# A change to a kernel

A Trainium2 kernel in raw Bass. Each change is traced through the code before it is run; then its result is given, and at the end why.

## The inputs

From the reference program:

~~~python
kernel_name = 'mk_seq_preln_d2_jaxref_r4_bf4af1'
~~~

The reference program's inputs, by name, type and shape:

~~~text
L0_attn_x: float32 [8, 512, 256]
L0_attn_W_in: float32 [256, 1024]
L0_attn_conv_k: float32 [4, 256, 512]
L0_attn_conv_b: float32 [512]
L0_attn_W_x: float32 [512, 96]
L0_attn_W_dt: float32 [64, 512]
L0_attn_b_dt: float32 [512]
L0_attn_A_log: float32 [512, 16]
L0_attn_D: float32 [512]
L0_attn_W_out: float32 [512, 256]
L0_ffn_ln1_w: float32 [256]
L0_ffn_ln1_b: float32 [256]
L0_ffn_ln2_w: float32 [256]
L0_ffn_ln2_b: float32 [256]
L0_ffn_conv_w: float32 [256, 1, 3]
L0_ffn_attn_w: float32 [256, 768]
L0_ffn_proj_w: float32 [256, 256]
L0_ffn_router_w: float32 [256, 4]
L0_ffn_expert_wv: float32 [4, 256, 2048]
L0_ffn_expert_proj: float32 [4, 1024, 256]
L1_attn_W_in: float32 [256, 1024]
L1_attn_conv_w: float32 [512, 1, 4]
L1_attn_ln_gamma: float32 [512]
L1_attn_ln_beta: float32 [512]
L1_attn_W_xproj: float32 [512, 33]
L1_attn_A_param: float32 [512, 16]
L1_attn_D: float32 [512]
L1_attn_W_out: float32 [512, 256]
L1_ffn_Wg: float32 [16, 256]
L1_ffn_bias_corr: float32 [16]
L1_ffn_W1: float32 [16, 128, 256]
L1_ffn_W2: float32 [16, 256, 128]
L1_ffn_Ws1: float32 [256, 256]
L1_ffn_Ws2: float32 [256, 256]
~~~

## The kernel

This version passes the check below. Parts that the changes do not touch are left out, as marked.

~~~python
from contextlib import ExitStack
import numpy as np
import concourse.bass as bass
from concourse import mybir
from concourse.alu_op_type import AluOpType as ALU
F32 = mybir.dt.float32
BF16 = mybir.dt.bfloat16
I32 = mybir.dt.int32
ACT = mybir.ActivationFunctionType
AX = mybir.AxisListType
NB = 8
T = 512
# ... lines 13 to 21 left out
    def take(self, shape, dt=F32, parts=128):
        n = int(np.prod(shape))
        w = n if dt == F32 else (n + 1) // 2
        a = self.t[0:parts, self.at:self.at + w]
        self.at += w
        assert self.at <= self.end, (self.at, self.end)
        if dt != F32:
            a = a.bitcast(dt)
        if len(shape) == 2:
            a = a.rearrange("p (a b) -> p a b", b=shape[1])
        elif len(shape) == 3:
            a = a.rearrange("p (a b c) -> p a b c", b=shape[1], c=shape[2])
        return a
class Own:
    def __init__(self, sem):
        self.sem, self.n = sem, 0
    def tick(self):
        self.n += 1
        return self.sem, 1
    def now(self):
        return self.sem, self.n
class Turns:
    def __init__(self, bufs, sems, before=None):
        self.bufs, self.sems, self.n = bufs, sems, len(bufs)
        self.before = before or [0] * len(bufs)
    def buf(self, use):
        return self.bufs[use % self.n]
    def over(self, use):
        return self.sems[use % self.n], 1
    def done(self, use):
        return self.sems[use % self.n], use // self.n + 1 + self.before[use % self.n]
class Landings:
    def __init__(self, sems, before):
        self.sems, self.n, self.before = sems, len(sems), before
    def over(self, use):
        return self.sems[use % self.n], 16
    def done(self, use):
        return self.sems[use % self.n], 16 * (use // self.n + 1) + self.before[use % self.n]
def b3(ap, n, shape):
    return ap.unsqueeze(n).to_broadcast(shape)
class Machine:
    def __init__(self, nc, st, d, out_dram):
        self.nc, self.st, self.d, self.out = nc, st, d, out_dram
        NF = 53248 - 512
        self.Z = st.enter_context(nc.sbuf_tensor("Z", [128, NF], F32))
# ... lines 67 to 72 left out
        self.ident = con.take([128])
# ... lines 74 to 84 left out
        self.posy = con.take([32]).bitcast(I32)
        self.R2 = Arena(self.Z, 8960, 8960 + 8192).take([32, 256])
        self.at, self.kept = None, {0: [], 1: []}
        self.own = {n: Own(self.sem(f"own_{n}")) for n in ("dve", "act", "pool")}
        self.stage = self.sem("stage_done")
        self.con = self.sem("d_con")
        self.setup = self.sem("setup")
        self.x_first, self.x_rest = self.sem("d_x_first"), self.sem("d_x_rest")
# ... lines 93 to 99 stand in the diff
        if self.at is None:
            return self.st.enter_context(self.nc.semaphore(name))
        kept = self.kept[self.at % 2]
        if self.taken == len(kept):
            kept.append(self.st.enter_context(self.nc.semaphore(name)))
        self.taken += 1
        return kept[self.taken - 1]
# ... lines 107 to 110 left out
    def load_con(self, e):
        e.dma_start(self.ident, self.d["ident"]).then_inc(self.con, 16)
# ... lines 113 to 119 left out
        before = self.free_n[at:at + n]
# ... lines 121 to 123 left out
    def landings(self, at, n, uses):
        before = self.land_n[at:at + n]
        for i in range(n):
            self.land_n[at + i] += 16 * len(range(i, uses, n))
        return Landings(self.land[at:at + n], before)
# ... lines 129 to 131 left out
    def clear(self, e, n):
        for sem in self.kept[n % 2]:
            e.sem_clear(sem)
# ... lines 135 to 137 left out
        ins = e.bn_stats(s6[:, i, :], src(i))
# ... lines 139 to 141 left out
        ins = e.bn_aggr(mv[:, i, :], s6[:, i, :])
    return ins
def act_rstd(e, m, own, sb):
    s6, mv, r = sb
    e.activation(r, mv[:, :, 1], ACT.Ln, bias=m.eps5).then_inc(*own.tick())
# ... lines 147 to 151 left out
        ins = e.tensor_scalar(dst(i), src(i), mv[:, i, 0:1], r[:, i:i + 1], ALU.subtract, ALU.mult)
# ... lines 153 to 155 left out
class StageA:
    def __init__(self, m):
        self.m = m
        ar = Arena(m.Z, m.LO, m.HI)
# ... lines 160 to 165 left out
        self.zero = ar.take([4])
        self.sb = take_stats(ar)
        self.nb = ar.take([4])
# ... lines 169 to 184 left out
        self.scr = [m.nc.dram_tensor(f"rows_b{q}", [16, 512], F32, kind="Internal").ap() for q in range(2)]
# ... lines 186 to 194 left out
        self.d_B = [m.sem(f"a_d_B{i}") for i in range(2)]
        self.s = {n: m.sem("a_" + n) for n in (
# ... lines 197 to 206 left out
    def made(self, *step):
        n = self.RINGS[step[0]]
        return self.s[f"made{n}"], self.uses[n][step] + 1
    def over(self, *step):
        n = self.RINGS[step[0]]
        return self.rings[n].done(self.uses[n][step])
# ... lines 213 to 262 left out
    def walk(self, **do):
        for what, *at in self.steps:
            if what in do:
                do[what](*at)
    def sp(self, e):
# ... lines 268 to 281 left out
        def spill(b):
            e.wait_ge(*self.over("mix", b))
# ... lines 284 to 294 left out
        self.walk(spill=spill, fill=fill)
    def pe(self, e):
        m, s, ident = self.m, self.s, self.m.ident
# ... lines 298 to 318 left out
        def bank(*step):
            o, over, before = self.bank(*step)
# ... lines 321 to 391 left out
        self.walk(win=win, tap=tap, flip=flip, lift=lift, conv=conv, mix=mix, side=side, step=step, turn=turn, back=back, proj=proj)
    def act(self, e):
# ... lines 394 to 400 left out
        def tapped(w):
            e.wait_ge(s["taps"], w + 1)
            e.activation(self.conv[:, w, 0, :], m.banks[2 * w], ACT.Copy).then_inc(s["tapped"], 1)
            if w == 3:
                e.wait_ge(s["tapped"], 8)
                for q in self.aa:
                    e.activation(q[:, :, 0], self.zero[:, 0:2], ACT.Copy).then_inc(*own.tick())
        def evac(out, *step, func=ACT.Copy, **kw):
            o, over, before = self.bank(*step)
            e.wait_ge(*self.made(*step))
            e.activation(out, o[0:out.shape[0], :], func, **kw).then_inc(*over)
        def rstd(b):
            e.wait_ge(s["moments"], b + 1)
            act_rstd(e, m, own, self.sb).then_inc(s["rstd"], 1)
        def norm(b):
            s6, mv, r = self.sb
            e.wait_ge(s["nb"], b + 1)
            if b:
                e.wait_ge(*self.made("flip", b - 1, 1))
# ... lines 420 to 423 left out
        def flipped(b, kb):
            if b:
                e.wait_ge(*self.made("conv", b - 1, 3))
                e.wait_ge(*self.made("lift", b - 1, 3))
            evac(self.n_fm[:, kb, 3:515], "flip", b, kb)
        def lifted(b, c):
            if b >= 2:
                e.wait_ge(*self.made("proj", b - 2, 1))
# ... lines 432 to 436 left out
        def silu(b):
            if b < NB:
                e.wait_ge(*self.over("conv", b, 3))
                e.activation(self.u[b % 3], self.u[b % 3], ACT.Silu).then_inc(s["u"], 1)
            if b:
                z = self.zs[(b - 1) % 2]
                e.wait_ge(*self.over("lift", b - 1, 3))
                e.activation(z, z, ACT.Silu).then_inc(s["gate"], 1)
            e.preload_act_table_set(LN_EXP)
        def mixed(b):
            if b:
                e.wait_ge(s["d_scr"], 16 * b)
                e.wait_ge(*self.made("step", b - 1, 3))
                e.wait_ge(*self.made("side", b - 1))
# ... lines 451 to 455 left out
        def soft(b):
            e.wait_ge(*self.over("step", b, 3))
            e.activation(self.de[b % 2], self.de[b % 2], ACT.Ln, bias=m.one).then_inc(s["raw"], 1)
# ... lines 459 to 468 left out
        def turn(k, f):
# ... lines 470 to 475 left out
            else:
                if b >= 2:
                    e.wait_ge(*self.made("back", b - 2, 3))
# ... lines 479 to 481 left out
        self.walk(won=won, tapped=tapped, rstd=rstd, norm=norm, flipped=flipped, lifted=lifted, conved=conved, silu=silu, mixed=mixed,
                  stepped=stepped, soft=soft, drive=drive, turn=turn)
    def dve(self, e):
# ... lines 485 to 489 left out
        e.tensor_copy(m.identb, m.ident).then_inc(m.setup, 1)
# ... lines 491 to 499 left out
        def stats(b):
            if b:
                e.wait_ge(m.x_rest, 16 * (NB - 1))
# ... lines 503 to 505 left out
            dve_stats(e, own, lambda i: m.X[:, 4 * b + i, :], self.sb).then_inc(s["moments"], 1)
        def minus(b):
            s6, mv, r = self.sb
            e.wait_ge(s["rstd"], b + 1)
            e.scalar_tensor_tensor(self.nb, mv[:, :, 0], -1.0, r, ALU.mult, ALU.mult).then_inc(s["nb"], 1)
        def sided(b):
            o, over, before = self.bank("side", b)
            e.wait_ge(*self.made("side", b))
            if b >= 2:
                e.wait_ge(s["yprod"], 32 * (b - 1))
            e.tensor_copy(self.ct[b % 2].rearrange(FLAT), o[:, 0:128]).then_inc(*over)
# ... lines 517 to 524 left out
        def turn(k, f):
# ... lines 526 to 528 left out
            if n == 0:
                e.wait_ge(*self.over("side", b))
                if b >= 2:
                    e.wait_ge(*self.made("back", b - 2, 3))
# ... lines 533 to 536 left out
        def gate(b, c):
            y, over, before = self.bank("back", b, c)
            z = self.zs[b % 2][:, c, :]
            e.wait_ge(*self.made("back", b, c))
# ... lines 541 to 544 left out
            e.tensor_tensor(z, y, z, ALU.mult).then_inc(*over)
        def back_to_x(b, j):
            o, over, before = self.bank("proj", b, j)
            e.wait_ge(*self.made("proj", b, j))
            xx = m.X[:, 4 * b + 2 * j:4 * b + 2 * j + 2, :].rearrange(FLAT)
            e.tensor_tensor(xx, xx, o, ALU.add).then_inc(*over)
        self.walk(won=won, tapped=tapped, stats=stats, minus=minus, sided=sided, clip=clip, recur=recur, turn=turn, gate=gate,
                  back_to_x=back_to_x)
    def pool(self, e):
        m, s = self.m, self.s
        e.memset(self.n_fm[:, :, 0:3], 0.0).then_inc(s["pads"], 1)
        def du(b):
            e.wait_ge(s["delta"], b + 1)
            e.wait_ge(s["u"], b + 1)
            e.tensor_tensor(self.du[b % 2], self.de[b % 2], self.u[b % 3], ALU.mult).then_inc(s["du"], 1)
        def fill(k, f):
            b, n = divmod(k, 16)
            if k % 16 == 0:
                e.wait_ge(s["du"], b + 1)
            e.wait_ge(self.d_B[k % 2], 16 * (k // 2 + 1))
            if k >= 4:
                e.wait_ge(s["turn_a"], 2 * (k - 4) + 2)
            e.tensor_tensor(self.h(k, f), self.du[b % 2][:, 2 * f:2 * f + 2, :],
                            b3(self.Bs[k % 2], 1, [128, 2, 512]), ALU.mult).then_inc(s["hin"], 1)
        def add(k):
            b, n = divmod(k, 16)
            if n == 0:
                return
            e.wait_ge(s["yprod"], 2 * k + 2)
            if n > 1:
                e.wait_ge(s["yadd"], 15 * b + n - 1)
            o = self.acc[b % 2][:, 2:4, :]
            e.tensor_tensor(o, o, self.pr[k % 2], ALU.add).then_inc(s["yadd"], 1)
        self.walk(du=du, fill=fill, add=add)
class Route:
    NE, REG = 4, 33 * 128
    AT = (0, 1, 2, 3, 5, 6, 8, 10, 17, 18, 20, 22, 24, 26)
    PIECES = len(AT)
    def __init__(self, m, ar, stage):
        self.m, self.b, NE = m, stage, self.NE
# ... lines 585 to 621 stand in the diff
            r = uses[step]
            e.wait_ge(*ring.done(r - 2))
            return ring.buf(r)
        def route(b, p):
            if p == 4:
                e.wait_ge(s["nt"], b + 1)
# ... lines 628 to 634 stand in the diff
                    e.wait_ge(*ring.done(uses["route", b, 4, kb]))
                e.wait_ge(s["d_r"], 48)
                o = bank("route", b, 6)
                for i in range(4):
                    for k in range(2):
                        ins = e.matmul(o[:, 4 * i:4 * i + 4], self.h2[b][:, k, i * 128:(i + 1) * 128], self.wr[:, k, :],
                                       start=k == 0, stop=k == 1)
                ins.then_inc(prod, 1)
            elif p == 8:
                o = bank("route", b, 8)
                e.wait_ge(s["ob"], b + 1)
                oh = self.ohb[:, 4 * b:4 * b + 4, :].rearrange(FLAT)
                e.matmul(o[:, 0:16], self.upper, oh, start=True, stop=False)
                e.matmul(o[:, 16:20], self.onesb, oh[:, 12:16], start=False, stop=False)
                e.matmul(o[:, 4:16], self.onesb, oh[:, 0:12], start=False, stop=False)
                for i in range(2, 5):
                    ins = e.matmul(o[:, 4 * i:20], self.onesb, oh[:, 0:20 - 4 * i], start=False, stop=i == 4)
                ins.then_inc(prod, 1)
        return route
    def act_steps(self, e):
        m, s, ring, uses, vec = self.m, self.s, self.b.ring, self.b.uses, self.m.vec
        def route(b, p):
            s6, mv, r = self.sb
            if p == 1:
                e.wait_ge(s["moments"], b + 1)
                act_rstd(e, m, m.own["act"], self.sb).then_inc(s["rstd"], 1)
# ... lines 661 to 674 stand in the diff
                    e.activation(self.h2[b][:, kb, :], ring.buf(u), ACT.Identity, bias=vec["ln2b"][:, kb:kb + 1],
                                 scale=vec["ln2w"][:, kb:kb + 1]).then_inc(*ring.over(u))
# ... lines 677 to 689 stand in the diff
        def route(b, p):
            o, shape = self.oh[:, 4 * b:4 * b + 4, :], [128, 4, 4, 4]
            row, col = lg.unsqueeze(2).to_broadcast(shape), lg.unsqueeze(3).to_broadcast(shape)
            if p == 0:
                if b < NB - 1:
                    e.wait_ge(self.b.s["end"], self.b.end_use["project", b, 1] + 1)
                if b:
                    e.wait_ge(s["nt"], b)
                dve_stats(e, own, lambda i: m.R2[:, 4 * b + i, :], self.sb).then_inc(s["moments"], 1)
            elif p == 2:
                s6, mv, r = self.sb
                e.wait_ge(s["rstd"], b + 1)
                e.scalar_tensor_tensor(self.nb, mv[:, :, 0], -1.0, r, ALU.mult, ALU.mult).then_inc(s["nb"], 1)
            elif p == 7:
                u = uses["route", b, 6]
                e.wait_ge(*self.b.made["route", b, 6])
                e.tensor_copy(lg.rearrange(FLAT), ring.buf(u)[:, 0:16]).then_inc(*ring.over(u))
                e.wait_ge(*ring.done(u))
# ... lines 708 to 719 left out
                e.tensor_copy(self.ohb[:, 4 * b:4 * b + 4, :], o).then_inc(s["ob"], 1)
            elif p == 9:
                u = uses["route", b, 8]
                bk = ring.buf(u)
                e.wait_ge(*self.b.made["route", b, 8])
# ... lines 725 to 730 left out
                e.tensor_tensor(self.run, self.run, bk[:, 16:20], ALU.add).then_inc(*ring.over(u))
                self.run_set = ring.done(u)
                e.wait_ge(*based)
                e.tensor_tensor(a, a, o, ALU.mult).then_inc(*own.tick())
                e.wait_ge(*own.now())
                e.tensor_reduce(self.pos[:, 4 * b:4 * b + 4], a, AX.X, ALU.add).then_inc(*own.tick())
# ... lines 737 to 755 stand in the diff
    QUADS = 4 * NB
    PREP = (
        (-12, ("stats",)), (-11, ("rstd",)), (-10, ("norm",)), (-9, ("stats2",)), (-8, ("rstd2",)), (-6, ("norm2",)),
        (-5, ("flip",)), (-4, ("flipped",)), (-3, ("taps", 0)), (-2, ("taps", 1)), (0, ("heads", 0)),
        (1, ("turned", 0)), (2, ("swap", 0)), (3, ("swapped", 0)), (4, ("high", 0)), (5, ("rest", 0)),
        (6, ("middle", 0), ("heads", 1)), (7, ("low", 0), ("turned", 1)), (8, ("swap", 1)), (9, ("swapped", 1)),
        (10, ("high", 1)), (11, ("rest", 1)), (12, ("middle", 1), ("heads", 2)), (13, ("low", 1), ("turned", 2)),
        (14, ("swap", 2)), (15, ("swapped", 2)), (16, ("high", 2)), (17, ("rest", 2)),
        (18, ("middle", 2), ("heads", 3)), (19, ("low", 2), ("turned", 3)), (20, ("swap", 3)), (21, ("swapped", 3)),
        (22, ("high", 3)), (23, ("rest", 3)), (24, ("middle", 3)), (25, ("low", 3)), (32, ("values", 0)),
        (33, ("valued", 0), ("values", 1)), (34, ("valued", 1)))
    EARLY = -26
    def __init__(self, m):
        self.m = m
        ar = Arena(m.Z, m.MID, m.HI)
# ... lines 771 to 777 left out
        self.hp, self.hc = ar.take([2, 514]), ar.take([2, 512])
# ... lines 779 to 790 left out
        self.ys, self.yf = ar.take([4, 128]), ar.take([2, 512])
        self.ubank, self.tbank = m.banks[0:2], m.banks[2:4]
        self.pvb, self.end = m.banks[4], m.banks[5]
        self.route = Route(m, ar, self)
        self.scr = [m.nc.dram_tensor(f"scr{i}", [128, 3, 512], BF16, kind="Internal").ap() for i in range(6)]
        self.d_scr = [m.sem(f"b_d_scr_{w}") for w in "qk"]
        self.d_stack = [[m.sem(f"b_d_stack{w}{i}") for i in range(3)] for w in "qk"]
        self.s = {n: m.sem("b_" + n) for n in (
            "d_w", "d_sel", "ready", "moments", "rstd", "once", "hn", "prod", "hc", "hi", "sub", "mid", "p3",
            "sc", "max", "rows", "mhi", "mrest", "mmid", "mlow", "st", "exp", "pv", "yq", "yb", "ys", "yt", "yf", "pj",
# ... lines 801 to 803 left out
        for step in self.steps + [("route", NB - 1, p) for p in range(Route.PIECES)]:
# ... lines 805 to 809 left out
        self.ring = m.ring(m.banks[6:8], len(self.uses))
        self.made, n = {}, {True: 0, False: 0}
        for step in self.uses:
            sort = step[0] == "route"
# ... lines 814 to 821 stand in the diff
                self.end_use[step] = len(self.end_use)
    def order(self):
        L, N = self.LAG, self.QUADS
        out = []
        for n in range(self.PREP[0][0] - 40, 10 * (N + L + 2)):
            q, u = divmod(n, 10)
            if n == self.EARLY:
                out.append(("load", 0))
            if q % 2 and u == 0 and q > 0:
                out.append(("load", (q + 1) // 2))
            if 0 <= q < N:
                out.append(("most", q, u))
            if q % 2 == 0 and 0 < q <= N:
                out.extend([("rows", q // 2 - 1)] if u == 0 else [("rowed", q // 2 - 1, u - 1)] if u < 5 else [])
# ... lines 836 to 853 left out
    def walk(self, **do):
        for what, *at in self.steps:
            if what in do:
                do[what](*at)
# ... lines 858 to 869 left out
    def sp(self, e):
# ... lines 871 to 879 left out
        def low(b, j4):
# ... lines 881 to 887 left out
        def load(w):
            if w >= 2 * NB:
                return
            if w >= 3:
                e.wait_ge(s["st"], 20 * (w - 2))
            for which in range(2):
                e.wait_ge(self.d_scr[which], 16 * (w + 1))
                order = (0, 1, 0, 2, 0, 1, 2, 1) if which else (0, 0, 1, 0, 2, 1, 1, 2)
                for row, part in enumerate(order):
# ... lines 897 to 903 stand in the diff
        e.wait_ge(s["ready"], 1)
        def bank(*step):
            r = self.uses[step]
            if r >= 2:
                e.wait_ge(*ring.done(r - 2))
            return ring.buf(r)
        def flip(b):
            e.wait_ge(s["hn"], b + 1)
            for kb in range(2):
                o = bank("flip", b, kb)
                for i in range(4):
                    ins = e.transpose(o[:, i * 128:(i + 1) * 128], self.hn[:, i, kb * 128:(kb + 1) * 128], ident)
                ins.then_inc(s["prod"], 1)
        def heads(b, j4):
            e.wait_ge(s["hc"], b + 2)
# ... lines 919 to 922 left out
            ins.then_inc(s["prod"], 1)
        def swap(b, j4):
            e.wait_ge(*ring.done(self.uses["heads", b, j4]))
            e.matmul(bank("swap", b, j4), self.swap, self.t1[:, 1, :], start=True, stop=True).then_inc(s["prod"], 1)
        def values(b, i2):
# ... lines 928 to 933 left out
            ins.then_inc(s["prod"], 1)
# ... lines 935 to 950 left out
        def rows(g):
# ... lines 952 to 957 left out
            ins.then_inc(s["rows"], 1)
# ... lines 959 to 972 left out
        def pv(q, part):
            b = q // 4
            if part == 0:
                if q % 4 == 0:
                    e.wait_ge(*ring.done(self.uses["values", b, 0]))
                    e.wait_ge(*ring.done(self.uses["values", b, 1]))
# ... lines 979 to 1005 left out
        def project(b, j):
            r = self.end_use["project", b, j]
            e.wait_ge(s["end"], r)
            for i in (2 * j, 2 * j + 1):
                for k in range(2):
                    ins = e.matmul(self.end[:, (i % 2) * 256:(i % 2 + 1) * 256], self.yf[:, k, i * 128:(i + 1) * 128],
                                   self.wp[:, k, :], start=k == 0, stop=k == 1)
            ins.then_inc(s["pj"], 1)
        self.walk(flip=flip, heads=heads, swap=swap, values=values, most=most, rows=rows, weight=weight, pv=pv, back=back,
                  feature=feature, project=project, route=self.route.pe_steps(e))
    def act(self, e):
        m, s, ring, own, vec = self.m, self.s, self.ring, self.m.own["act"], self.m.vec
        e.preload_act_table_set(LN_EXP)
        def rstd(b):
            e.wait_ge(s["moments"], 2 * b + 1)
            act_rstd(e, m, own, self.sb).then_inc(s["rstd"], 1)
        def rstd2(b):
            e.wait_ge(s["moments"], 2 * b + 2)
            act_rstd(e, m, own, self.sb2).then_inc(s["rstd"], 1)
# ... lines 1025 to 1031 stand in the diff
                e.activation(self.hp[:, kb, 2:514], ring.buf(r), ACT.Identity, bias=vec["ln1b"][:, kb:kb + 1],
                             scale=vec["ln1w"][:, kb:kb + 1]).then_inc(*ring.over(r))
        def high(b, j4):
            g = 4 * b + j4
            e.wait_ge(*ring.done(self.uses["swap", b, j4]))
# ... lines 1037 to 1043 left out
        def valued(b, i2):
# ... lines 1045 to 1047 left out
            e.wait_ge(*self.made["values", b, i2])
            e.activation(self.vt[b % 2][:, 2 * i2:2 * i2 + 2, :, 0:16],
                         ring.buf(r).rearrange("p (a h c) -> p a h c", a=2, c=16), ACT.Copy).then_inc(*ring.over(r))
        def rowed(g, p):
            r, x = self.end_use["rows", g], self.mp[g % 2]
            if p == 0:
                e.wait_ge(s["rows"], g + 1)
# ... lines 1055 to 1070 left out
                e.wait_ge(s["yb"], q)
            e.activation(self.yq, self.pvb, ACT.Copy).then_inc(s["yq"], 1)
        def featured(g):
            r = self.end_use["feature", g]
            e.wait_ge(s["yt"], g + 1)
# ... lines 1076 to 1083 stand in the diff
                  pved=pved, featured=featured, route=self.route.act_steps(e))
    def dve(self, e):
        m, s, ring, own = self.m, self.s, self.ring, self.m.own["dve"]
        e.wait_ge(s["d_w"], 80)
        e.tensor_copy(m.maskb, self.mask).then_inc(s["ready"], 1)
        e.wait_ge(s["hc"], 1)
# ... lines 1090 to 1093 left out
        ins.then_inc(s["ready"], 1)
        def stats(b):
            dve_stats(e, own, lambda i: m.X[:, 4 * b + i, :], self.sb).then_inc(s["moments"], 1)
        def norm(b):
            e.wait_ge(s["rstd"], 2 * b + 1)
            dve_normalize(e, lambda i: m.X[:, 4 * b + i, :], lambda i: m.R2[:, 4 * b + i, :],
                          self.sb).then_inc(s["once"], 1)
        def stats2(b):
            e.wait_ge(s["once"], b + 1)
            dve_stats(e, own, lambda i: m.R2[:, 4 * b + i, :], self.sb2).then_inc(s["moments"], 1)
        def norm2(b):
            e.wait_ge(s["rstd"], 2 * b + 2)
            if b:
                e.wait_ge(*self.made["values", b - 1, 1])
            dve_normalize(e, lambda i: m.R2[:, 4 * b + i, :], lambda i: self.hn[:, i, :],
                          self.sb2).then_inc(s["hn"], 1)
        def taps(b, kb):
            w = m.vec["convw"]
            for k in range(2):
                e.wait_ge(*ring.done(self.uses["flip", b, k]))
            o = self.hc[:, kb, :]
            e.tensor_scalar(o, self.hp[:, kb, 0:512], w[:, 3 * kb:3 * kb + 1], None, ALU.mult).then_inc(*own.tick())
# ... lines 1116 to 1120 left out
            if kb:
                ins.then_inc(s["hc"], 1)
        def turned(b, j4):
            r = self.uses["heads", b, j4]
            if b or j4:
                e.wait_ge(*ring.done(self.uses["swap", b - (j4 == 0), (j4 - 1) % 4]))
            e.wait_ge(*self.made["heads", b, j4])
            for j in (1, 0):
                ins = e.tensor_tensor(self.t1[:, j, :], ring.buf(r), self.cs[:, 2 * (j4 % 2) + j, :], ALU.mult)
            ins.then_inc(*ring.over(r))
        def swapped(b, j4):
            g, r = 4 * b + j4, self.uses["swap", b, j4]
            e.wait_ge(*self.made["swap", b, j4])
            e.wait_ge(*ring.done(self.uses["heads", b, j4]))
            if g >= 2:
                e.wait_ge(s["p3"], g - 1)
            e.tensor_tensor(self.kr[g % 2], self.t1[:, 0, :], ring.buf(r), ALU.add).then_inc(*ring.over(r))
        def most(q, u):
            n, g = 10 * q + u, q // 2
            e.wait_ge(s["sc"], n + 1)
            if q % 2 == 0 and u == 0 and g >= 2:
                e.wait_ge(s["rows"], g - 1)
# ... lines 1143 to 1171 left out
        def projected(b, j):
            r = self.end_use["project", b, j]
            e.wait_ge(s["pj"], 2 * b + j + 1)
            rr = m.R2[:, 4 * b + 2 * j:4 * b + 2 * j + 2, :].rearrange(FLAT)
            e.tensor_tensor(rr, rr, self.end, ALU.add).then_inc(s["end"], 1)
        self.walk(stats=stats, norm=norm, stats2=stats2, norm2=norm2, taps=taps, turned=turned, swapped=swapped, most=most,
                  rowed=rowed, backed=backed, projected=projected, route=self.route.dve_steps(e))
    def pool(self, e):
        s = self.s
        for x in self.mp:
            e.memset(x, 0.0)
# ... lines 1183 to 1188 stand in the diff
            e.wait_ge(s["hi"], g + 1)
            e.tensor_tensor(r, r, p3[:, 0, :], ALU.subtract).then_inc(s["sub"], 1)
        def low(b, j4):
            g = 4 * b + j4
            r, p3 = self.kr[g % 2], self.parts[g % 2]
            e.wait_ge(s["mid"], g + 1)
            e.tensor_tensor(p3[:, 2, :], r, p3[:, 1, :], ALU.subtract).then_inc(s["p3"], 1)
        self.walk(rest=rest, low=low, route=self.route.pool_steps(e))
class StageC:
    NE, NS = 4, 35
    def __init__(self, m, route):
        self.m, self.route = m, route
        NE, NS, posy = self.NE, self.NS, m.posy
        self.posy, self.pos, self.oh, self.run, self.tab = posy, route.pos, route.oh, route.run, route.tab
        ar = Arena(m.Z, m.MID, m.HI - 1380)
        self.wv = ar.take([NE * 4096])
        self.we = ar.take([NE * 2048])
        self.rt = ar.take([16])
        self.cmp, self.tb = ar.take([4, NS]), ar.take([5])
        self.es, self.loc, self.st0 = ar.take([NS]), ar.take([NS]), ar.take([NS])
# ... lines 1209 to 1233 stand in the diff
    def walk(self, **do):
        for what, at in self.slots:
            if what in do:
                do[what](at)
    def sp(self, e):
        m, d, s = self.m, self.m.d, self.s
# ... lines 1240 to 1252 stand in the diff
                        d["L0_ffn_expert_proj"][x].rearrange("(k p) m -> p k m", p=128)).then_inc(self.d_we, 16)
        for c in range(self.NS):
            e.wait_ge(s["y"], c + 1)
            e.dma_start(self.rows_y[128 * c:128 * (c + 1)], self.yo[c % 3]).then_inc(self.d_rows[c % 3], 16)
        for c in range(self.NS - 3, self.NS):
            e.wait_ge(self.d_rows[c % 3], 16 * (c // 3 + 1))
    def pe(self, e):
        m, s, ident = self.m, self.s, self.m.ident
        route = self.route.pe_steps(e)
        for p in range(Route.PIECES):
            route(NB - 1, p)
# ... lines 1264 to 1266 left out
        def head(c):
            e.wait_ge(*self.d_gr.done(c))
# ... lines 1269 to 1273 left out
        def ups(c):
            e.wait_ge(s["hs"], c + 1)
            if c == 0:
                e.wait_ge(self.d_cv, 16 * self.NE)
# ... lines 1278 to 1294 left out
        def downs(c):
# ... lines 1296 to 1299 left out
            else:
                e.wait_ge(self.d_we, 16 * self.NE)
# ... lines 1302 to 1305 left out
        self.walk(head=head, ups=ups, flips=flips, downs=downs)
    def act(self, e):
        m, s = self.m, self.s
        route = self.route.act_steps(e)
# ... lines 1310 to 1314 left out
        def ups(c):
# ... lines 1316 to 1325 left out
        def downs(c):
            e.wait_ge(s["dn"], c + 1)
            if c >= 3:
                e.wait_ge(self.d_rows[c % 3], 16 * (c // 3))
            e.activation(self.yo[c % 3], db[:, 0:256], ACT.Copy).then_inc(s["y"], 1)
        self.walk(ups=ups, flips=flips, downs=downs)
    def dve(self, e):
        m, s, own, vec, tab = self.m, self.s, self.m.own["dve"], self.m.vec, self.tab
        t128, slots, ebase, pcol = tab[:, 0:32], tab[:, 32:67], tab[:, 67:75], tab[:, 75:76]
        route = self.route.dve_steps(e)
# ... lines 1336 to 1339 left out
        e.wait_ge(self.route.s["posi"], NB)
# ... lines 1341 to 1368 left out
        e.tensor_scalar(st0, es, float(Route.REG), pcol, ALU.mult, ALU.add).then_inc(*own.tick())
# ... lines 1370 to 1386 left out
        def head(c):
# ... lines 1388 to 1394 left out
        def ups(c):
# ... lines 1396 to 1405 left out
        self.walk(head=head, ups=ups, flips=flips)
    def pool(self, e):
        m, s = self.m, self.s
        route = self.route.pool_steps(e)
# ... lines 1410 to 1434 stand in the diff
        ar = Arena(m.Z, m.LO, m.HI)
        self.gy = [ar.take([256]) for _ in range(4)]
        self.An = ar.take([4, 512])
        self.wout = ar.take([4, 256])
# ... lines 1439 to 1445 left out
        self.nb = ar.take([4])
        self.pj = ar.take([4, 33])
# ... lines 1448 to 1452 left out
        self.nt = ar.take([4, 256])
# ... lines 1454 to 1459 left out
        self.yf = [ar.take([4, 128]) for _ in range(2)]
        self.wb, self.tb, self.ob = m.banks[0:2], m.banks[2], m.banks[3]
# ... lines 1462 to 1468 left out
        self.s = {n: m.sem("d_" + n) for n in (
# ... lines 1470 to 1513 left out
    def walk(self, **do):
        for what, *at in self.steps:
            if what in do:
                do[what](*at)
# ... lines 1518 to 1526 left out
    def pe(self, e):
        m, s, ring, ident = self.m, self.s, self.ring, self.m.ident
        def bank(*step):
            r = self.use(*step)
            if r >= 4:
                e.wait_ge(*ring.done(r - 4))
            return ring.buf(r)
        def flip(b, kb):
            e.wait_ge(s["nt"], b + 1)
# ... lines 1536 to 1538 left out
            ins.then_inc(s["prod"], 1)
        def lift(b, c):
            if b == 0:
                e.wait_ge(s["d_w"], 64)
            for kb in range(2):
                e.wait_ge(*ring.done(self.use("flip", b, kb)))
# ... lines 1545 to 1547 left out
            ins.then_inc(s["prod"], 1)
        def conv(b, c):
            e.wait_ge(s["consts"], 1)
            e.wait_ge(*ring.done(self.use("lift", b, c)))
# ... lines 1552 to 1554 left out
            ins.then_inc(s["prod"], 1)
        def turnx(b, i):
# ... lines 1557 to 1560 left out
            ins.then_inc(s["prod"], 1)
        def back(b, kb):
            for i in range(4):
                e.wait_ge(*ring.done(self.use("turnx", b, i)))
# ... lines 1565 to 1567 left out
            ins.then_inc(s["prod"], 1)
        def xproj(b):
            for kb in range(4):
                e.wait_ge(*ring.done(self.use("back", b, kb)))
# ... lines 1572 to 1576 left out
            ins.then_inc(s["prod"], 1)
        def rep(b):
# ... lines 1579 to 1583 left out
            ins.then_inc(s["prod"], 1)
# ... lines 1585 to 1594 left out
        def turnw(w):
            e.wait_ge(s["wt"], w + 1)
            if w:
                e.wait_ge(s["yf"], w)
# ... lines 1599 to 1601 left out
        def proj(w):
            e.wait_ge(s["yf"], w + 1)
# ... lines 1604 to 1608 left out
        self.walk(flip=flip, lift=lift, conv=conv, turnx=turnx, back=back, xproj=xproj, rep=rep, sum=sums, turnw=turnw,
                  proj=proj)
    def act(self, e):
# ... lines 1612 to 1614 left out
        def decay(b):
# ... lines 1616 to 1618 left out
            e.activation(self.An, self.An, ACT.Ln, bias=m.one).then_inc(s["an"], 1)
        def evac(out, *step, func=ACT.Copy, **kw):
            r = self.use(*step)
            e.wait_ge(s["prod"], r + 1)
            e.activation(out, ring.buf(r), func, **kw).then_inc(*ring.over(r))
        def rstd(b):
            e.wait_ge(s["moments"], 2 * b + 1)
            act_rstd(e, m, own, self.sb).then_inc(s["rstd"], 1)
        def norm(b):
            s6, mv, r = self.sb
            e.wait_ge(s["nb"], b + 1)
# ... lines 1630 to 1688 left out
        self.walk(decay=decay, rstd=rstd, norm=norm, flipped=flipped, lifted=lifted, conved=conved, silu=silu, rstd2=rstd2, xf=xf,
                  soft=soft, grow=grow, wout=wout)
    def dve(self, e):
# ... lines 1692 to 1720 left out
            e.scalar_tensor_tensor(self.nb, mv[:, :, 0], -1.0, r, ALU.mult, ALU.mult).then_inc(s["nb"], 1)
# ... lines 1722 to 1744 left out
        def pj(b):
# ... lines 1746 to 1789 left out
        self.walk(consts=consts, spread=spread, bound=bound, add=add, stats=stats, minus=minus, taps=taps, stats2=stats2, xn=xn, pj=pj, clip=clip, scalars=scalars,
                  scale=scale, gate=gate, acc=acc)
    def pool(self, e):
        m, s, ring = self.m, self.s, self.ring
        e.memset(self.xp[:, :, 0:3], 0.0).then_inc(s["pads"], 1)
        def fetch(b):
            for i in range(4 * b, 4 * b + 4):
                if i >= 4:
                    e.wait_ge(s["added"], i - 3)
                e.indirect_dma_start(self.gy[i % 4], None, self.c.rows_y,
                                     bass.IndirectOffsetOnAxis(ap=self.c.posy[:, i:i + 1], axis=0)).then_inc(
                                         *self.d_gy.over(i))
        def zx(b):
            e.wait_ge(s["gate"], b + 1)
            if b >= 2:
                e.wait_ge(s["yf"], 4 * (b - 1))
            for kb in range(4):
                e.wait_ge(*ring.done(self.use("back", b, kb)))
                ins = e.tensor_tensor(self.zx[b % 2][:, kb, :], self.xf[:, kb, :], self.z[:, kb, :], ALU.mult)
            ins.then_inc(s["zx"], 1)
        self.walk(fetch=fetch, zx=zx)
class StageE:
    PIECES = 18
    def __init__(self, m):
        self.m = m
        ar = Arena(m.Z, m.MID, m.HI)
# ... lines 1816 to 1820 left out
        self.bias = ar.take([16])
# ... lines 1822 to 1824 left out
        self.nt = ar.take([4, 256])
# ... lines 1826 to 1854 left out
    def walk(self, **do):
        for what, *at in self.steps:
            if what in do:
                do[what](*at)
# ... lines 1859 to 1874 left out
    def pe(self, e):
        m, s, ring, ident = self.m, self.s, self.ring, self.m.ident
# ... lines 1877 to 1930 left out
        self.walk(prep=prep, hidden=hidden, down=down)
# ... lines 1932 to 1957 left out
        self.walk(prep=prep, hidden=hidden)
# ... lines 1959 to 2050 left out
        self.walk(prep=prep, hidden=hidden, down=down)
    def pool(self, e):
        m, s = self.m, self.s
        def prep(b, p):
            if p == 8:
                e.wait_ge(s["ms"], b + 1)
                if b:
                    e.wait_ge(s["cw"], b)
                q = self.ms.rearrange("p a (g e) -> p (a g) e", e=4)
                for j, (x, y) in enumerate([(0, 1), (0, 2), (0, 3), (1, 2), (1, 3), (2, 3)]):
                    ins = e.tensor_tensor(self.gp[:, j, :], q[:, :, x], q[:, :, y], ALU.add)
                ins.then_inc(s["gp"], 1)
            elif p in (11, 15):
                n, (gt, eq) = (4, self.rk4) if p == 11 else (16, self.rk16)
                e.wait_ge(s["rkd"], 2 * b + (1 if p == 11 else 2))
                e.tensor_tensor(eq, eq, m.tri[:, 0:n, 0:n].unsqueeze(1).to_broadcast([128, 4, n, n]),
                                ALU.mult).then_inc(*m.own["pool"].tick())
                e.wait_ge(*m.own["pool"].now())
                e.tensor_tensor(gt, gt, eq, ALU.add).then_inc(s["rkp"], 1)
        self.walk(prep=prep)
# ... lines 2071 to 2109 left out
def _shape_constants():
# ... lines 2111 to 2127 left out
    tab = np.zeros((128, 108), f)
# ... lines 2129 to 2172 left out
~~~

## The check

Each version is built for the chip and then run in the instruction-level simulator with its race detector on. The run must end, and the outputs must be finite and agree with the reference within bounds. A version can fail by a data race, a semaphore race, a deadlock, NaN or inf, wrong values, a read of memory that it has not written, or a refusal by the build. The simulator fills memory that was never written with NaN and refuses most reads of bytes that still belong to an earlier tile. The race detector takes semaphore waits and drains, with what follows from them, as order. Queue order serves between TensorE's matmuls and transposes, except in the row-tile case below; on another engine it does not order a compute instruction's write after an earlier compute instruction's read, whatever the distance. It also counts as data races, when nothing orders them, two engines on one PSUM bank and 32-partition quadrant, reads included; two matmuls from different row tiles of one tiling mode into one bank and quadrant; and two Pool instructions in which different Q7 cores both read or both write the same 16 partitions, the cores being counted from each operand's start partition. A wait on an engine's compute instruction covers its earlier compute instructions. Most reads of SBUF or PSUM bytes last written under another tensor's name are refused, padding included.

## Change 1, to the kernel above

~~~diff
--- before.py
+++ after.py
@@ -93,7 +93,6 @@
         self.bank_free = [self.sem(f"bank_free{i}") for i in range(4)]
         self.free_n = [0] * 4
         self.d_out = self.sem("d_out")
-        self.d_lists = self.sem("d_lists")
         self.land = [self.sem(f"d_land{i}") for i in range(8)]
         self.land_n = [0] * 8
     def sem(self, name):
@@ -585,37 +584,24 @@
         self.wr = ar.take([2, 4])
         self.upper, self.onesb = ar.take([128], BF16), ar.take([128], BF16)
         self.upf = ar.take([128])
-        self.tab = ar.take([32 + 35 + 8 + 1 + 32])
-        self.ids = ar.take([32]).bitcast(I32)
+        self.tab = ar.take([32 + 35 + 8 + 1])
         self.oh = ar.take([32, 4])
         self.ohb = ar.take([32, 4], BF16)
         self.run = ar.take([4])
         self.pos = ar.take([32])
         self.posi = ar.take([32]).bitcast(I32)
         self.rt = ar.take([4, 4])
-        self.zero = ar.take([132]).bitcast(I32)
         self.sb, self.nb = take_stats(ar), ar.take([4])
         self.lg, self.gt, self.eq = ar.take([4, 4]), ar.take([4, 4, 4]), ar.take([4, 4, 4])
-        self.lists = m.nc.dram_tensor("lists", [NE * self.REG, 1], I32, kind="Internal").ap()
-        self.rows_n = m.nc.dram_tensor("rows_n", [4096, 256], F32, kind="Internal").ap()
+        self.rows_n = m.nc.dram_tensor("rows_n", [NE * self.REG, 256], F32, kind="Internal").ap()
         self.s = {n: m.lasting("r_" + n) for n in (
-            "d_r", "d_l", "ready", "zero", "moments", "rstd", "nb", "nt", "prod", "ob", "posi", "d_rows")}
+            "d_r", "d_fill", "moments", "rstd", "nb", "nt", "prod", "ob", "posi", "d_rows")}
         self.nt, self.h2 = {}, {}
     def sp(self, e):
         m, d, s = self.m, self.m.d, self.s
         e.dma_start(self.wr, d["L0_ffn_router_w"].rearrange("(k p) m -> p k m", p=128)).then_inc(s["d_r"], 16)
         e.dma_start(self.upf, d["upper"]).then_inc(s["d_r"], 16)
-        e.dma_start(self.tab, d["tab"]).then_inc(s["d_r"], 16)
-        e.wait_ge(s["zero"], 1)
-        e.dma_start(self.lists.rearrange("(p n) o -> p (n o)", p=128), self.zero).then_inc(s["d_l"], 16)
-    def sp_steps(self, e):
-        s = self.s
-        def route(b, p):
-            if p == 4:
-                e.wait_ge(s["nt"], b + 1)
-                e.dma_start(self.rows_n[512 * b:512 * (b + 1)].rearrange("(i p) c -> p i c", p=128),
-                            self.nt[b]).then_inc(s["d_rows"], 16)
-        return route
+        e.dma_start(self.tab, d["tab"][:, 0:76]).then_inc(s["d_r"], 16)
     def pe_steps(self, e):
         m, s, ring, uses, prod = self.m, self.s, self.b.ring, self.b.uses, self.s["prod"]
         def bank(*step):
@@ -628,7 +614,7 @@
                 for kb in range(2):
                     o = bank("route", b, 4, kb)
                     for i in range(4):
-                        ins = e.transpose(o[:, i * 128:(i + 1) * 128], self.nt[b][:, i, kb * 128:(kb + 1) * 128], m.ident)
+                        ins = e.transpose(o[:, i * 128:(i + 1) * 128], self.nt[b][i][:, kb * 128:(kb + 1) * 128], m.ident)
                     ins.then_inc(prod, 1)
             elif p == 6:
                 for kb in range(2):
@@ -661,14 +647,14 @@
             elif p == 3:
                 e.wait_ge(s["nb"], b + 1)
                 if b < NB - 1:
-                    e.wait_ge(self.b.s["pj"], 2 * (b + 1))
+                    e.wait_ge(self.b.s["hc"], min(b + 4, NB) + 1)
                 for i in range(4):
-                    ins = e.activation(self.nt[b][:, i, :], m.R2[:, 4 * b + i, :], ACT.Identity, bias=self.nb[:, i:i + 1],
+                    ins = e.activation(self.nt[b][i], m.R2[:, 4 * b + i, :], ACT.Identity, bias=self.nb[:, i:i + 1],
                                        scale=r[:, i:i + 1])
                 ins.then_inc(s["nt"], 1)
             elif p == 5:
                 if b < NB - 1:
-                    e.wait_ge(self.b.s["hc"], min(b + 4, NB) + 1)
+                    e.wait_ge(self.b.s["pj"], 2 * (b + 1))
                 for kb in range(2):
                     u = uses["route", b, 4, kb]
                     e.wait_ge(*self.b.made["route", b, 4, kb])
@@ -677,13 +663,11 @@
         return route
     def dve(self, e):
         s, own = self.s, self.m.own["dve"]
-        e.memset(self.zero, 0).then_inc(s["zero"], 1)
         e.wait_ge(s["d_r"], 48)
         e.tensor_copy(self.upper, self.upf)
         e.memset(self.onesb, 1.0)
         e.memset(self.run, 0.0).then_inc(*own.tick())
         self.run_set = own.now()
-        e.tensor_copy(self.ids, self.tab[:, 76:108]).then_inc(s["ready"], 1)
     def dve_steps(self, e):
         m, s, own, ring, uses = self.m, self.s, self.m.own["dve"], self.b.ring, self.b.uses
         lg, gt, eq, a, ebase = self.lg, self.gt, self.eq, self.rt, self.tab[:, 67:75]
@@ -737,19 +721,23 @@
                 e.wait_ge(*own.now())
                 e.tensor_copy(self.posi[:, 4 * b:4 * b + 4], self.pos[:, 4 * b:4 * b + 4]).then_inc(s["posi"], 1)
         return route
+    def pool(self, e):
+        size = self.REG * 256
+        some = self.m.d["L0_ffn_expert_wv"].rearrange("x k m -> (x k m)")[0:size].rearrange("(p n) -> p n", p=128)
+        for x in range(self.NE):
+            e.dma_start(self.rows_n[x * self.REG:(x + 1) * self.REG].rearrange("(p n) c -> p (n c)", p=128),
+                        some).then_inc(self.s["d_fill"], 16)
     def pool_steps(self, e):
-        m, s = self.m, self.s
+        s = self.s
         def route(b, p):
             if p < 10:
                 return
             if p == 10:
                 e.wait_ge(s["posi"], b + 1)
-                if b == 0:
-                    e.wait_ge(s["ready"], 1)
-                    e.wait_ge(s["d_l"], 16)
+                e.wait_ge(s["d_fill"], 16 * self.NE)
             c = 4 * b + p - 10
-            e.indirect_dma_start(self.lists, bass.IndirectOffsetOnAxis(ap=self.posi[:, c:c + 1], axis=0),
-                                 self.ids[:, c:c + 1], None).then_inc(m.d_lists, 16)
+            e.indirect_dma_start(self.rows_n, bass.IndirectOffsetOnAxis(ap=self.posi[:, c:c + 1], axis=0),
+                                 self.nt[b][p - 10], None).then_inc(s["d_rows"], 16)
         return route
 class StageB:
     LAG = 3
@@ -814,8 +802,8 @@
             n[sort] += 1
             self.made[step] = (self.route.s if sort else self.s)["prod"], n[sort]
         for b in range(NB - 1):
-            self.route.nt[b] = self.yf.rearrange("p a (b c) -> p (a b) c", c=256)
-            self.route.h2[b] = self.hp[:, :, 2:514]
+            self.route.nt[b] = [self.hp[:, i // 2, 2 + 256 * (i % 2):258 + 256 * (i % 2)] for i in range(4)]
+            self.route.h2[b] = self.yf
         self.end_use = {}
         for step in self.steps:
             if step[0] in ("rows", "back", "feature", "project"):
@@ -897,7 +885,7 @@
                     e.dma_start(self.stacks[which][w % 3][16 * row:16 * row + 16],
                                 self.scr[w % 3 + 3 * which][:, part, :].rearrange("(h j) t -> j h t", j=16)).then_inc(
                                     self.d_stack[which][w % 3], 16)
-        self.walk(low=low, load=load, route=self.route.sp_steps(e))
+        self.walk(low=low, load=load)
     def pe(self, e):
         m, s, ring, ident = self.m, self.s, self.ring, self.m.ident
         e.wait_ge(s["d_w"], 80)
@@ -1025,7 +1013,8 @@
         def flipped(b):
             e.wait_ge(s["hc"], b + 1)
             if b >= 4:
-                e.wait_ge(*self.made["route", b - 4, 6])
+                e.wait_ge(*self.made["route", b - 4, 4, 1])
+                e.wait_ge(self.route.s["d_rows"], 64 * (b - 3))
             for kb in range(2):
                 r = self.uses["flip", b, kb]
                 e.wait_ge(*self.made["flip", b, kb])
@@ -1076,8 +1065,7 @@
             if g % 2 == 0:
                 e.wait_ge(s["pj"], g)
             if g % 2 == 0 and g >= 2:
-                e.wait_ge(self.route.s["d_rows"], 16 * (g // 2))
-                e.wait_ge(*self.made["route", g // 2 - 1, 4, 1])
+                e.wait_ge(*self.made["route", g // 2 - 1, 6])
             e.activation(self.yf[:, g % 2, :], self.end, ACT.Copy).then_inc(s["end"], 1)
         e.wait_ge(s["ready"], 2)
         self.walk(rstd=rstd, rstd2=rstd2, flipped=flipped, high=high, middle=middle, valued=valued, rowed=rowed, weight=weight,
@@ -1183,6 +1171,7 @@
         for x in self.vt:
             e.memset(x[:, :, :, 16:32], 1.0)
         e.memset(self.hp[:, :, 0:2], 0.0).then_inc(s["hc"], 1)
+        self.route.pool(e)
         def rest(b, j4):
             g = 4 * b + j4
             r, p3 = self.kr[g % 2], self.parts[g % 2]
@@ -1209,25 +1198,23 @@
         self.esi = ar.take([NS]).bitcast(I32)
         self.start = ar.take([NS]).bitcast(I32)
         self.nt, self.h2 = ar.take([4, 256]), ar.take([2, 512])
-        route.nt[NB - 1], route.h2[NB - 1] = self.nt, self.h2
-        self.li = [ar.take([1]) for _ in range(4)]
+        route.nt[NB - 1], route.h2[NB - 1] = [self.nt[:, i, :] for i in range(4)], self.h2
         self.gr = [ar.take([256]) for _ in range(4)]
         self.hs = [ar.take([2, 128]) for _ in range(2)]
         self.sg = [ar.take([2, 512]) for _ in range(2)]
         self.af = [ar.take([8, 128]) for _ in range(2)]
         self.yo = [ar.take([256]) for _ in range(3)]
         self.gy = [self.af[j // 4].rearrange(FLAT)[:, 256 * (j % 4):256 * (j % 4) + 256] for j in range(8)]
-        self.lists, self.rows_n = route.lists, route.rows_n
+        self.rows_n = route.rows_n
         self.rows_y = m.nc.dram_tensor("rows_y", [NS * 128, 256], F32, kind="Internal").ap()
         self.s = {n: m.sem("c_" + n) for n in (
             "slot", "posy", "ht", "hs", "up", "silu", "mul", "flp", "fa", "fv", "dn", "y")}
         self.d_cv, self.d_we = m.sem("c_d_cv"), m.sem("c_d_we")
         self.d_rows = [m.sem(f"c_d_rows{i}") for i in range(3)]
-        self.d_li = m.landings(4, 4, NS)
         self.d_gr = m.landings(0, 4, NS)
         self.slots = [("head", 0), ("head", 1)]
         for c in range(NS + 1):
-            for what, i in (("ups", c), ("fetch", c + 4), ("rows", c + 3), ("head", c + 2), ("downs", c - 1),
+            for what, i in (("ups", c), ("rows", c + 4), ("head", c + 2), ("downs", c - 1),
                             ("flips", c)):
                 if 0 <= i < NS:
                     self.slots.append((what, i))
@@ -1240,13 +1227,8 @@
         def load(x):
             e.dma_start(self.wv[:, 4096 * x:4096 * (x + 1)].rearrange("p (k m) -> p k m", k=2),
                         d["L0_ffn_expert_wv"][x].rearrange("(k p) m -> p k m", p=128)).then_inc(self.d_cv, 16)
-        load(0)
-        load(1)
-        route = self.route.sp_steps(e)
-        for p in range(Route.PIECES):
-            route(NB - 1, p)
-        load(2)
-        load(3)
+        for x in range(self.NE):
+            load(x)
         e.wait_ge(s["ht"], 2)
         for x in range(self.NE):
             e.dma_start(self.we[:, 2048 * x:2048 * (x + 1)].rearrange("p (k m) -> p k m", k=8),
@@ -1410,25 +1392,15 @@
         for p in range(Route.PIECES):
             route(NB - 1, p)
         e.wait_ge(s["slot"], 1)
-        e.wait_ge(m.d_lists, 16 * 4 * NB)
-        e.wait_ge(self.route.s["d_rows"], 16 * NB)
-        def fetch(c):
-            if c >= 4:
-                e.wait_ge(*self.d_gr.done(c - 4))
-            e.indirect_dma_start(self.li[c % 4].bitcast(I32), None, self.lists,
-                                 bass.IndirectOffsetOnAxis(ap=self.start[:, c:c + 1], axis=0)).then_inc(*self.d_li.over(c))
+        e.wait_ge(self.route.s["d_rows"], 64 * NB)
         def rows(c):
-            e.wait_ge(*self.d_li.done(c))
             if c >= 4:
                 e.wait_ge(s["ht"], c - 3)
             e.indirect_dma_start(self.gr[c % 4], None, self.rows_n,
-                                 bass.IndirectOffsetOnAxis(ap=self.li[c % 4].bitcast(I32), axis=0)).then_inc(
-                                     *self.d_gr.over(c))
+                                 bass.IndirectOffsetOnAxis(ap=self.start[:, c:c + 1], axis=0)).then_inc(*self.d_gr.over(c))
         for c in range(4):
-            fetch(c)
-        for c in range(3):
             rows(c)
-        self.walk(fetch=fetch, rows=rows)
+        self.walk(rows=rows)
 class StageD:
     def __init__(self, m, c):
         self.m, self.c = m, c
~~~

### Trace

1. Hunks in order.
- Machine: `d_lists` removed.
- Route init: `tab` shrinks from 108 to 76 columns. `ids`, `zero` and `lists` go, and `rows_n` grows to 16896 x 256. The semaphores `d_l`, `ready` and `zero` go, and `d_fill` comes.
- Route sp: the tab load is sliced and the zero fill dropped. `sp_steps` is removed.
- pe p4: `nt[b]` becomes a list of four slices.
- act p3/p5: the waits on `pj` and `hc` trade places.
- Route dve: the memset and the ids copy are removed.
- Route pool: four DRAM fills are added, and the scatter now sends rows of `nt[b]`.
- StageB: `nt[b]` moves from `yf` to `hp`, and `h2[b]` from `hp` to `yf`.
- `flipped` and `featured` get new waits; the pool calls the fill.
- StageC: `fetch`, `li` and `d_li` are removed. `rows` gathers with `start`, and the final `d_rows` wait becomes 64*NB.

2. Tab and `d_r`. `d["tab"][:, 0:76]` is loaded into a 76-column tile. The readers are `tab[:, 67:75]` and `tab[:, 75:76]`, both inside. `d_r` still gets three DMAs, 48, matching `e.wait_ge(s["d_r"], 48)`. Every printed use of the removed `ready`, `zero` and `d_l` left with them.

3. Does the fill fit its source? `size` = 4224*256 = 1,081,344. The loads of `wv` split 256 rows into k=2 and place 4096 columns per expert, so an expert is 256 x 2048 and four are 2,097,152 elements. The slice fits. Per row of 128 that is 8448 elements, and the destination `(p n) c -> p (n c)` gives 33*256 = 8448. The four destinations are disjoint. Source and destination have one dtype, so nothing is cast. The padding rows are therefore finite weights.

4. Fill against scatter. Each fill adds 16 to `d_fill`, and at p == 10 the pool runs `e.wait_ge(s["d_fill"], 16 * self.NE)`, 64, the full count. All fills have then landed before the first scatter. Two scatters in flight do not hit one row, because each token is given its own position in an expert's region. The Trainium skill's DMA page requires unique indices within one DMA, and that holds too.

5. Stage C gather. The list lookup mapped slot to token row; now the token's row itself sits at the slot. `st0` is `es * REG + pcol`, an index into the same 16896-row space as `posi`. `rows(c)` waits `ht` >= c-3 for reuse of `gr[c % 4]`. The four primed calls c = 0..3 plus `("rows", c + 4)` cover 4..34 once each. `e.wait_ge(self.route.s["d_rows"], 64 * NB)` = 512 equals 8 blocks * 4 DMAs * 16. The gathered values are right, given intact `nt` rows.

6. Shapes of the new `nt`. Slice i of `hp` is `[i // 2, 2 + 256*(i % 2) : 258 + 256*(i % 2)]`: columns 2..258 and 258..514 of two rows of 514. The pad columns 0:2 stay zero. Each slice is [128, 256], and PE reads 128-column parts of it. `yf` is [2, 512], the shape that `h2` needs.

7. `yf` as `h2`. ACT p5 writes it after `pj` >= 2(b+1), so the projection reads of block b are over. PE p6 reads it. The next overwrite, `featured(2b+2)`, waits `made["route", b, 6]`. For b = 6 that is g = 14, which exists. Closed for every block 0..6.

8. `hp` as `nt`, first trips. At b = 0, p3 waits `hc` >= min(4, 8)+1 = 5. The pool memset gives 1 and each block's taps one more, so taps(3) is done. Then `flipped(4)` overwrites `hp`. It waits `made["route", 0, 4, 1]` for the transposes and `d_rows` >= 64*(4-3) = 64 for the four scatters of block 0. Only block 0 can have posted by then, since `nt[1]` is written later on ACT, so 64 means all four. Closed.

9. Could `flipped(4)` wait for ever? It needs pool pieces 10..13 of block 0, at offsets 20..26 in `AT`. The placement of route steps in `order` is left out. The range starts at PREP[0][0] - 40 and `EARLY` = -26 follows low(0,1) at 7-40 = -33+6 = -27, which suggests that PREP of block b' sits at 40b'-40+offset. Then flipped(b+3) is at 40b+76 and flipped(b+4) at 40b+116. A route starting near 40b+80 ends near 40b+106, before it. The printed lines show no cycle.

10. Last guarded trip. `flipped(7)` waits `d_rows` >= 64*4 = 256, so the scatters of block 3 are complete before `hp` is rewritten. Then route(4,3) writes `nt[4]` into `hp` after `hc` >= min(8, 8)+1 = 9.

11. What protects `nt[4]` from the next write? There is no `flipped(8)`. The next writer of `hp` is ACT at route(5,3): `e.activation(self.nt[b][i], ...)`. Its waits are `nb` >= 6 and `hc` >= min(9, 8)+1 = 9. The `hc` wait was already satisfied for block 4. `nb` comes from DVE p2, which waits `rstd`; that comes from ACT p1 after `moments`; that comes from DVE p0, which waits `end` and `nt` >= 5. None of these comes from the pool's DMAs.

12. The other readers of `nt[4]`. PE's transposes are ordered, because ACT's own route(4,5) waits `made["route", 4, 4, 1]` earlier in its stream. The four indirect DMAs of route(4, 10..13) read `self.nt[b][p - 10]` and post only to `d_rows`. The printed waits on `d_rows` are `flipped` (at most 256) and stage C (512). `flipped` never asks for 320. Pool's wait on `posi` comes before issuing and does not report completion, and before route(5,3) the pool does not signal that the reads are over. By the DMA page of the Trainium skill, a wait for the full completion count would give that order. So the scatter reads of block 4 and the ACT writes of block 5 on the same `hp` bytes have nothing between them.

13. Was it covered before? The old `featured` waited `d_rows` >= 16*(g // 2) up to g = 14, that is blocks 0..6. That wait left with the move of `nt` out of `yf`, and its replacement in `flipped` covers only blocks 0..3. Block 5 against block 6 has the same gap. Block 6's scatter also has no printed completion wait before stage C reuses the MID arena.

14. Weighing. Values could well come out right, since about 40 schedule units separate issue from overwrite, but the detector judges by order. The unordered pair exists on every schedule, first at route(5,3) inside stage B. The deadlock question in step 9 rests on left-out placement and looks closed. The forecast is a data race on `hp` between the block 4 row scatters and ACT's block 5 normalised rows.

Verdict before the run: it fails with a data race (chance of passing: 7 in 100).

### Result

The version failed with a data race.

~~~text
RaceCondition: Single-core race (core 0)
WRITE(Z) without proper synchronization with prior op READ(Z) that updates r_d_rows to 272, but this WRITE only waited on r_d_rows >= 256. The prior op is SDMA packets on SWDGE queue 0 (qPoolDynamic) engines 0,1,2,3,4,5,6,7,8,9,10,11,12,13,14,15 (#20 on engine 0).
Prior Instruction I-34589 :  PL DMACopy out=[dt.float32@rows_n_set:[[256, 16896], [1, 256]]] in=[dt.float32@Z_set+22090:[[52736, 128], [1, 256]], dt.int32@Z_set+51940:[[52736, 128], [1, 1]], R[Pool_last_index_34587]] queue=qPoolDynamic mode=Copy oob_is_err=True cce_op=AluOpType.bypass single_packet=False ant_dge_precooked=False  update:S[r_d_rows]+=16
Current Instruction I-30941 : ACT Activation wait:S[b_hc]>=9 out=[dt.float32@Z_set+22090:[[52736, 128], [1, 256]]] in=[dt.float32@Z_set+14080:[[52736, 128], [1, 256]], dt.float32@Z_set+52008:[[52736, 128], [1, 1]], dt.float32@Z_set+52004:[[52736, 128], [1, 1]], 0] func=ActivationFunctionType.Identity 
~~~

## Trying a fix

Steps 11 to 13 found this: `r_d_rows` 272 is the first scatter of block 4 (256+16), and the ACT write at `Z`+22090 is route(5,3), which waits only `b_hc` >= 9. Block 6 into stage C's `wv` loads would be the same slip if the left-out stage hand-over lines do not order it.

~~~diff
--- before.py
+++ after.py
@@ -649,4 +649,6 @@
                 if b < NB - 1:
                     e.wait_ge(self.b.s["hc"], min(b + 4, NB) + 1)
+                if 5 <= b < NB - 1:
+                    e.wait_ge(s["d_rows"], 64 * b)
                 for i in range(4):
                     ins = e.activation(self.nt[b][i], m.R2[:, 4 * b + i, :], ACT.Identity, bias=self.nb[:, i:i + 1],
@@ -1184,4 +1186,5 @@
             e.tensor_tensor(p3[:, 2, :], r, p3[:, 1, :], ALU.subtract).then_inc(s["p3"], 1)
         self.walk(rest=rest, low=low, route=self.route.pool_steps(e))
+        e.wait_ge(self.route.s["d_rows"], 64 * (NB - 1))
 class StageC:
     NE, NS = 4, 35
@@ -1228,4 +1231,5 @@
             e.dma_start(self.wv[:, 4096 * x:4096 * (x + 1)].rearrange("p (k m) -> p k m", k=2),
                         d["L0_ffn_expert_wv"][x].rearrange("(k p) m -> p k m", p=128)).then_inc(self.d_cv, 16)
+        e.wait_ge(self.route.s["d_rows"], 64 * (NB - 1))
         for x in range(self.NE):
             load(x)
~~~

ACT now waits for 320 and 384 before rewriting `hp`; later scatters need the rows written after that wait. Pool waits for 448 before block 7's scatters, so SP's wait for 448 cannot be filled by them. The block 4 and 5 pieces likely precede the waits by a dozen schedule units, so no cycle shows. The left-out order and a further hidden fault remain the risk. Chance of passing: 83 in 100.

The patched version passed the check.

The run confirms that the patch orders the block 4 rewrite; it was not run on a chip. The ACT wait cures the fault. The waits for 448 guess at left-out stage hand-over lines: no run shows block 6 raced, so they may be surplus. "waits only `b_hc` >= 9" omits `nb` >= 6; "a dozen schedule units" is 17 to 23 by `AT`, if the blocks stand 40 units apart as step 9 inferred from left-out placement.

## Why change 1 failed

The deciding rule, from the Trainium skill's DMA page, is that a DMA is known to be done, its reads included, once its full completion count has arrived; the issue of the DMA shows nothing of the kind. No wait before route(5, 3) follows from the completion of block 4's scatters. Before the change `nt` lay in `yf`, and `featured` asked for that count before every rewrite, up to g = 14. `hp` has no such rewriter after `flipped(7)`. A chip has no order here either and could scatter block 5's rows as block 4's; not run.

The trace in hindsight. The forecast was right, by the right cause, and steps 11 and 12 decided it. Step 2 is false in "The readers are `tab[:, 67:75]` and `tab[:, 75:76]`": stage C also reads `tab[:, 0:32]` and `tab[:, 32:67]`, four printed slices, all within 76 columns. Step 9 rested on left-out placement; the patched version keeps those waits and ends, which settles that doubt in the simulator. Step 13's gap of block 5 against block 6 is closed by the wait for 384. Its point about block 6 and stage C's arena stays open: the order between the stages is left out. Step 14 is false in "about 40 schedule units separate issue from overwrite": with the placement that step 9 inferred, 40 units separate the same step of two blocks, while block 4's scatters stand at offsets 20 to 26 in `AT` and route(5, 3) at 40 + 3 = 43, so the gap is 17 to 23 units.

To carry over. When a change moves DMA-read data into another buffer, list every later writer of that buffer, including those in the last blocks, where a writer that carries the wait may no longer run. Check that each is ordered after the reads of the DMAs that use the old bytes, for instance by a wait for their full completion count, its own or one that it follows through other waits.
